# A change to a kernel

A Trainium2 kernel in raw Bass. Each change is traced through the code before it is run; then its result is given, and at the end why.

## The inputs

From the reference program:

~~~python
kernel_name = 'mk_conv_preact_d1_conv_nhwc16_r2_6c1e6b'
_drawn_inputs = setup_inputs
def setup_inputs(seed: int=0):
    np.random.seed(seed)
    _w = jnp.asarray
    def _rec_inputs():
        import jax
        import jax.numpy as jnp
        _gk = jax.random.key(seed)
        x = -0.0002928 + 1 * jax.random.normal(jax.random.fold_in(_gk, 1), (8, 256, 32, 16), jnp.float32)
        return x
    x = _rec_inputs()
    def _L0_conv_setup():
        import jax, jax.numpy as jnp
        import numpy as np
        B, S, C_IN, M = (8, 256, 32, 16)
        C_OUT, N_HEADS = (32, 8)
        C_H = C_OUT * N_HEADS
        def _mv_linear(x, W, b):
            return jnp.einsum('oc,bscm->bsom', W, x) + b[None, None, :, None]
        key = jax.random.key(seed)
        ks = jax.random.split(key, 9)
        scale = 0.02
        return {'x': jax.random.normal(ks[0], (B, S, C_IN, M), dtype=jnp.float32), 'Wq': jax.random.normal(ks[1], (C_H, C_IN), dtype=jnp.float32) * scale, 'bq': jnp.zeros((C_H,), dtype=jnp.float32), 'Wk': jax.random.normal(ks[2], (C_H, C_IN), dtype=jnp.float32) * scale, 'bk': jnp.zeros((C_H,), dtype=jnp.float32), 'Wv': jax.random.normal(ks[3], (C_H, C_IN), dtype=jnp.float32) * scale, 'bv': jnp.zeros((C_H,), dtype=jnp.float32), 'Wo': jax.random.normal(ks[4], (C_OUT, C_H), dtype=jnp.float32) * scale, 'bo': jnp.zeros((C_OUT,), dtype=jnp.float32)}
    _L0_conv_all = _L0_conv_setup()
    _L0_conv_in = {k: v for k, v in _L0_conv_all.items() if k in ('Wq', 'bq', 'Wk', 'bk', 'Wv', 'bv', 'Wo', 'bo')}
    del _L0_conv_all
    return {'x': x, 'L0_conv_Wq': _L0_conv_in['Wq'], 'L0_conv_bq': _L0_conv_in['bq'], 'L0_conv_Wk': _L0_conv_in['Wk'], 'L0_conv_bk': _L0_conv_in['bk'], 'L0_conv_Wv': _L0_conv_in['Wv'], 'L0_conv_bv': _L0_conv_in['bv'], 'L0_conv_Wo': _L0_conv_in['Wo'], 'L0_conv_bo': _L0_conv_in['bo']}
def setup_inputs(seed=0):
    import zlib
    import numpy as np
    out = dict(_drawn_inputs(seed))
    spreads = {'L0_conv_bq': (0.0, 0.388),
     'L0_conv_bk': (0.0, 0.338),
     'L0_conv_bv': (0.0, 0.1),
     'L0_conv_bo': (0.0, 0.1)}
    factors = {'L0_conv_Wq': 8.0, 'L0_conv_Wk': 3.111}
    for name, (base, spread) in spreads.items():
        noise = np.random.default_rng([zlib.crc32(name.encode()), seed]).standard_normal(out[name].shape)
        drawn = base * np.exp(spread * noise) if base else spread * noise
        out[name] = jnp.asarray(drawn.astype(out[name].dtype))
    for name, factor in factors.items():
        out[name] = (out[name] * factor).astype(out[name].dtype)
    return out
~~~

## The kernel

This version passes the check below. Parts that the changes do not touch are left out, as marked.

~~~python
import numpy as np
from contextlib import ExitStack
import concourse.bass as bass
from concourse import mybir
B, S, C, M = 8, 256, 32, 16
CH = 256
G = 8
P = 128
Q = P // C
T = M // Q
SC = S // P
HC = CH // P
PER_GROUP = S * C * (M // G)
EPS = 1e-5
NP = 3
ST = NP * (C + 1)
DIAG = 0
SAME = DIAG + C
MEAN = SAME + P
PICK = MEAN + 2 * P
ONES = PICK + M
LOMASK = ONES + C
OWN = LOMASK + 1
PAIR = OWN + Q
BLO = PAIR + 2
TLO = BLO + 1
PICKT = TLO + 1
NCONST = PICKT + T
ANCHOR = {1: 1, 2: 12, 3: 24, 4: 37, **{j: M * (j - 2) + 3 for j in range(5, B)}}
CHAIN = dict(
    sum_rows=-19, mean=-16, gram=-11, variance=-6, t01_product=0, tb_product=3, t23_product=4,
    sum_groups=-18, read_mean=-15, read_gram=-9, sum_diagonal=-8, read_variance=-5,
    read_t0=1, read_t1=2, read_tb=4, read_t2=5, read_t3=6,
)
NEVER = -1000
HI_FIRST, SPLIT_WQ = 6, 9
EARLY = {
    1: {**CHAIN, **dict(sum_rows=NEVER, mean=NEVER, gram=NEVER, sum_groups=NEVER, read_mean=NEVER, read_gram=NEVER,
                        sum_diagonal=NEVER, variance=-1, read_variance=-1, t23_product=2, tb_product=1,
                        read_t0=0, read_t1=1, read_tb=2, read_t2=3, read_t3=4)},
    2: {**CHAIN, **dict(sum_rows=-11, mean=-9, gram=-7, variance=-4, sum_groups=-11, read_mean=-9,
                        read_gram=-6, sum_diagonal=-5, read_variance=-4)},
    3: {**CHAIN, **dict(sum_rows=-14, mean=-12, gram=-10, sum_groups=-13, read_mean=-11)},
    4: {**CHAIN, **dict(sum_rows=-17, mean=-14, sum_groups=-16, read_mean=-13)},
    5: {**CHAIN, **dict(sum_rows=-18, sum_groups=-17)},
}
OUT = dict(read_acc=3, a_columns=4, read_a=6, weights=12, read_weights=14,
           y01_product=11, read_y01=12, y23_product=15)
OUT_LAST = dict(read_acc=3, a_columns=4, read_a=5, weights=8, read_weights=10,
                y01_product=1, read_y01=3, y23_product=2, read_y23=4,
                y01_second=12, read_y01_second=13, y23_second=13, read_y23_second=14)
def due(step, slot):
    for j, anchor in ANCHOR.items():
        if slot == anchor + EARLY.get(j, CHAIN)[step]:
            return j
    return None
def shape_constants():
# ... lines 58 to 61 left out
    for hf in range(2):
        rows = (p // C) % 2 == hf
        k[rows, MEAN + hf * P:MEAN + (hf + 1) * P] = -1.0 / (PER_GROUP * C)
    for m in range(M):
        k[C * (m % Q) + m // Q, PICK + m] = 1.0
# ... lines 67 to 78 left out
def build(nc, x_rows, x_cols, wq_stack, wq_rep, bq_rep, wk_rep, bk_rep, wv, wo, bv, bo_rep, consts, y_cols):
    f32 = mybir.dt.float32
    f32r = mybir.dt.float32r
    ALU = mybir.AluOpType
    ACT = mybir.ActivationFunctionType
    AX = mybir.AxisListType
    NS = 4
    NE = 2 * Q
    LEAD = 2
    AHEAD = 3
    ctx = ExitStack()
    with ctx:
        def sb(name, shape, dt=f32):
            return ctx.enter_context(nc.sbuf_tensor(name, shape, dt))
        def bank(name):
            return ctx.enter_context(nc.psum_tensor(name, [P, 512], f32))
        def sem(name):
            return ctx.enter_context(nc.semaphore(name))
# ... lines 97 to 105 left out
        bq_rows = sb("bq_rows", [P, T, CH], f32r)
        bk_sb = sb("bk_sb", [P, CH])
        wv_sb = sb("wv_sb", [P, HC, C])
        wo_sb = sb("wo_sb", [P, HC, C])
# ... lines 110 to 116 left out
        xc = sb("xc", [P, SC, M, C + 1])
        xcT = sb("xcT", [P, 2, T, S])
        part = sb("part", [P, G // 2])
        nm = sb("nm", [P, G])
        nm_own = sb("nm_own", [P, T, 2])
        nmT = sb("nmT", [P, B, T])
        gram = sb("gram", [P, T, C + 1])
        gdiag = sb("gdiag", [P, T, C])
        trace = sb("trace", [P, T])
        vare = sb("vare", [P, T])
        rs2 = sb("rs2", [P, T])
        rs = sb("rs", [P, B, T])
        gnorm = sb("gnorm", [P, T, C])
        ssum = sb("ssum", [P, T])
        sblk = sb("sblk", [P, 2, Q, T])
        sblk_first = sb("sblk_first", [P, Q, C // T, T])
        tb_rows = sb("tb_rows", [P, CH])
        tb_hi = sb("tb_hi", [P, CH], f32r)
        tb_st = sb("tb_st", [P, CH], f32r)
        t_sb = sb("t_sb", [P, 2, T + 1, CH])
        t_parts = sb("t_parts", [P, 2, 2, T + 1, CH], f32r)
        stack = sb("stack", [ST, 2, Q, T, CH], f32r)
        negmax = sb("negmax", [P, NS, HC])
        rowsum = sb("rowsum", [P, NE // Q, Q, HC])
        e_sb = sb("e_sb", [P, NE, HC, CH])
        recip = sb("recip", [P, T, Q, HC, C])
# ... lines 143 to 151 left out
        bx = bank("bx")
        by = bank("by")
        bz = bank("bz")
        k_loaded = sem("k_loaded")
        bq_loaded = sem("bq_loaded")
# ... lines 157 to 182 left out
        ssum_done = sem("ssum_done")
        sblk_done = sem("sblk_done")
        t01_mm = sem("t01_mm")
        t23_mm = sem("t23_mm")
        tb_mm = sem("tb_mm")
        t_read = sem("t_read")
# ... lines 189 to 212 left out
        def after(eng, s, count):
            if count > 0:
                eng.wait_ge(s, count)
        def rows_of(eng, j):
            eng.wait_ge(xs_loaded[j], 16)
            return xs[:, j]
        def stat_bank(j):
            return acc if j == 1 else bx
        def t23_bank(j):
            return {0: bx}.get(j, bz)
        def y23_bank(j):
            return bx if j >= B - 3 else bz
# ... lines 225 to 232 left out
        def _(sp):
            def load_rows(j):
                sp.dma_start(xs[:, j], x_rows[j]).then_inc(xs_loaded[j], 16)
            def load_cols(j):
                sp.dma_start(xT[:, j], x_cols[j]).then_inc(xT_loaded[j], 16)
            def stack_up(j):
# ... lines 239 to 241 left out
                def high(q):
                    part = t_parts[C * q:C * q + C, side, 0, None, 0:T, :].to_broadcast([C, 2, T, CH])
                    sp.dma_start(stack[0:2 * C, side, q, :, :].bitcast(f32), part.bitcast(f32)
                                 ).then_inc(stacked[side][q], 16)
                def low(q):
                    sp.dma_start(stack[2 * C:3 * C, side, q, :, :].bitcast(f32),
                                 t_parts[C * q:C * q + C, side, 1, 0:T, :].bitcast(f32)).then_inc(stacked[side][q], 16)
                def bias(part):
                    dst = stack[NP * C:NP * C + 2, side] if part == 0 else stack[NP * C + 2:ST, side]
                    src = t_parts[0:2 * M, side, 0, T, :] if part == 0 else t_parts[0:M, side, 1, T, :]
                    sp.dma_start(dst.bitcast(f32), src.bitcast(f32)).then_inc(bias_stacked[side], 16)
                for q in range(Q):
                    high(q)
# ... lines 255 to 259 left out
            def store(j):
                sp.wait_ge(y01_read, j + 1)
                sp.wait_ge(y23_read, j + 1)
                sp.dma_start(y_cols[j], yb[:, j % 2]).then_inc(y_stored[j % 2], 16)
# ... lines 264 to 285 left out
        def _(pe):
            def sum_rows(j):
                src = rows_of(pe, j)
                dst = stat_bank(j)
                if j == 2:
                    pe.wait_ge(t_read, T)
                if j >= 3:
                    pe.wait_ge(vare_done, j)
                for ch in range(SC):
                    for hf in range(2):
                        k = 2 * ch + hf
                        mm = nc.tensor.matmul(dst[C * k:C * k + C, 0:CH], ones_m,
                                              src[:, ch, 8 * hf:8 * hf + 8, :].rearrange("p m c -> p (m c)"),
                                              start=True, stop=True)
                mm.then_inc(part_mm, 1)
            def mean(j):
                pe.wait_ge(part_done, j + 1)
                dst = stat_bank(j)
                for hf in range(2):
                    mm = nc.tensor.matmul(dst[:, 4 * hf:4 * hf + 4], k_sb[:, MEAN + P * hf:MEAN + P * hf + P],
                                          part[:, :], start=True, stop=True)
                mm.then_inc(mean_mm, 1)
            def gram_of(j):
                pe.wait_ge(mean_done, j + 1)
                pe.wait_ge(centred, j + 1)
                if j < 2:
                    pe.wait_ge(centred_by_dve, j + 1)
                if j == 0:
                    pe.wait_ge(set_zeros, 1)
                dst = stat_bank(j)
                for t in range(T):
                    for ch in range(SC):
                        for q in range(Q):
                            mm = nc.tensor.matmul(dst[C * q:C * q + C, (C + 1) * t:(C + 1) * (t + 1)],
                                                  xc[:, ch, Q * t + q, 0:C], xc[:, ch, Q * t + q, :],
                                                  start=(ch == 0), stop=(ch == SC - 1))
                mm.then_inc(gram_mm, 1)
            def variance(j):
                pe.wait_ge(gram_done, j + 1)
                pe.wait_ge(trace_done, j + 1)
                nc.tensor.matmul(stat_bank(j)[:, 0:T], same_m, trace[:, :], start=True, stop=True).then_inc(var_mm, 1)
            def t_product(j, first, done, dst):
                pe.wait_ge(gnorm_done, j + 1)
                if first == 0:
                    after(pe, t_read, T * j)
                    after(pe, y23_read, j - 4)
                elif dst is bz:
                    pe.wait_ge(t_read, T * j + 2)
                for i in range(2):
                    for q in range(Q):
                        rows = slice(C * q, C * q + C)
                        mm = nc.tensor.matmul(dst[rows, CH * i:CH * i + CH], gnorm[rows, first + i, :],
                                              wk_sb[rows, :], start=True, stop=True)
                mm.then_inc(done, 1)
            def tb_product(j):
                pe.wait_ge(sblk_done, j + 1)
                after(pe, tb_done, j)
                after(pe, a_done, j - 2)
                nc.tensor.matmul(by[0:2 * M, 0:CH], sblk[:, :, :, :].rearrange("p k q t -> p (k q t)"), wk_sb[:, :],
                                 start=True, stop=True).then_inc(tb_mm, 1)
            def tb_product_first():
                pe.wait_ge(sblk_done, 1)
                nc.tensor.matmul(by[:, 0:CH], sblk_first[:, :, :, :].rearrange("p q k t -> p (q k t)"), wk_sb[:, :],
                                 start=True, stop=True).then_inc(tb_mm, 1)
            def score_first(halves):
                for p, h in halves:
                    t, q = p // Q, p % Q
                    pe.wait_ge(t_read, t + 1)
                    after(pe, exped, p - NS + 1)
                    rows = slice(C * q, C * q + C)
                    nc.tensor.matmul(s_bank[p % NS][:, CH * h:CH * h + CH], wq_sb[rows, P * h:P * h + P],
                                     t_sb[rows, 0, t, :], start=True, stop=False)
                for p, h in halves:
                    t, q = p // Q, p % Q
                    rows = slice(C * q, C * q + NP * T)
                    mm = nc.tensor.matmul(s_bank[p % NS][:, CH * h:CH * h + CH], bq_rows[rows, t, P * h:P * h + P],
                                          tb_st[rows, :], start=False, stop=True)
                    if h == HC - 1:
                        mm.then_inc(scores, 1)
            def score(b, p):
                if b == 0:
                    score_first([(p, 1), (p + 1, 0)] if p + 1 < M else [(p, 1)])
                    return
                side = b % 2
                pe.wait_ge(stacked[side][p % Q], 32 * ((b + 1) // 2))
                pe.wait_ge(bias_stacked[side], 32 * ((b + 1) // 2))
                if b == 1 and p == 0:
                    pe.wait_ge(set_dve, 2)
                n = M * b + p
                after(pe, exped, n - NS + 1)
                for h in range(HC):
                    mm = nc.tensor.matmul(s_bank[p % NS][:, CH * h:CH * h + CH], wq_st[:, P * h:P * h + P],
                                          stack[:, side, p % Q, p // Q, :], start=True, stop=True)
                mm.then_inc(scores, 1)
            def column_sums(b, t, h):
                if h == 0:
# ... lines 382 to 390 left out
                if h == HC - 1:
                    mm.then_inc(summed, 1)
            def a_columns(j):
                if j == 0:
                    pe.wait_ge(set_pool, 1)
                pe.wait_ge(acc_read, j + 1)
                pe.wait_ge(tb_done, min(j + 3, B))
                after(pe, beff_done, j)
                for h in range(HC):
                    mm = nc.tensor.matmul(by[:, M * h:M * h + M], a_sb[:, P * h:P * h + P], pick_m,
                                          start=True, stop=True)
                mm.then_inc(a_mm, 1)
            def weights(j):
                pe.wait_ge(ws_done, j + 1)
# ... lines 405 to 410 left out
                for h in range(HC):
                    for q in range(Q):
                        a_q = aT[:, h, :].rearrange("p (t q) -> p t q", q=Q)[:, :, q]
                        mm = nc.tensor.matmul(by[C * q:C * q + C, P:P + T], wobv[:, h, :], a_q,
                                              start=(h == 0), stop=(h == HC - 1))
                mm.then_inc(w_mm, 1)
            def y_product(j, first, done):
                pe.wait_ge(wf_done, j + 1)
                pe.wait_ge(xcT_done, j + 1)
                dst = bz if first == 0 else y23_bank(j)
                pe.wait_ge(t_read, T * (min(j + 5, B) if j < B - 3 else B))
                after(pe, y01_read, j)
                after(pe, y23_read, j)
                if first == 2 and dst is bz:
                    pe.wait_ge(y01_read, j + 1)
                if dst is bx:
                    pe.wait_ge(vare_done, B)
                for i in range(2):
                    for q in range(Q):
                        rows = slice(C * q, C * q + C)
                        mm = nc.tensor.matmul(dst[rows, S * i:S * i + S], wf[rows, j % 2, first + i, :],
                                              xcT[rows, j % 2, first + i, :], start=True, stop=True)
                mm.then_inc(done, 1)
            def element(b):
                last = b == B - 1
                at = OUT_LAST if last else OUT
                for p in range(M):
                    slot = M * b + p
                    if p + AHEAD < M:
                        score(b, p + AHEAD)
                    elif not last:
                        score(b + 1, p + AHEAD - M)
                    if (j := due("sum_rows", slot)) is not None:
                        sum_rows(j)
                    if slot >= Q + 1 and p % Q in (1, 2):
                        n = (slot - Q - 1) // Q
                        column_sums(n // T, n % T, p % Q - 1)
                    if b >= 1 and p == at["a_columns"]:
                        a_columns(b - 1)
                    if (j := due("mean", slot)) is not None:
                        mean(j)
                    if (j := due("t01_product", slot)) is not None:
                        t_product(j, 0, t01_mm, bz)
                    if (j := due("tb_product", slot)) is not None:
                        tb_product(j)
                    if (j := due("t23_product", slot)) is not None:
                        t_product(j, 2, t23_mm, bz)
                    if (j := due("gram", slot)) is not None:
                        gram_of(j)
                    if b >= 1 and p == at["weights"]:
                        weights(b - 1)
                    if b >= 2 and p == at["y01_product"]:
                        y_product(b - 2, 0, y01_mm)
                    if (j := due("variance", slot)) is not None:
                        variance(j)
                    if b >= 2 and p == at["y23_product"]:
                        y_product(b - 2, 2, y23_mm)
                    if last and p == at["y01_second"]:
                        y_product(b - 1, 0, y01_mm)
                    if last and p == at["y23_second"]:
                        y_product(b - 1, 2, y23_mm)
            pe.wait_ge(k_loaded, 16)
            sum_rows(0)
            mean(0)
            sum_rows(1)
            gram_of(0)
            mean(1)
            variance(0)
            pe.wait_ge(w_loaded, 16 * 8)
            t_product(0, 0, t01_mm, bz)
            tb_product_first()
            t_product(0, 2, t23_mm, t23_bank(0))
            pe.wait_ge(bq_done, 1)
            pe.wait_ge(tb_split, 2)
            score_first([(0, 0)])
            score(0, 0)
            gram_of(1)
            for p in range(1, AHEAD):
                score(0, p)
            for b in range(B):
                element(b)
            for h in range(HC):
                column_sums(B - 1, T - 1, h)
            a_columns(B - 1)
            weights(B - 1)
            y_product(B - 1, 0, y01_mm)
            y_product(B - 1, 2, y23_mm)
        @block.vector
        def _(dve):
            def sum_groups(j):
                dve.wait_ge(part_mm, j + 1)
                after(dve, mean_mm, j)
                nc.vector.tensor_reduce(part[:, :], stat_bank(j)[:, 0:CH].rearrange("p (g e) -> p g e", g=G // 2),
                                        op=ALU.add, axis=AX.X).then_inc(part_done, 1)
            def read_mean(j):
                dve.wait_ge(mean_mm, j + 1)
                after(dve, centred, j)
                after(dve, nm_own_done, j)
                nc.vector.tensor_copy(nm[:, :], stat_bank(j)[:, 0:G]).then_inc(mean_done, 1)
            def read_gram(j):
                dve.wait_ge(gram_mm, j + 1)
                after(dve, sblk_done, j)
                nc.vector.tensor_copy(gram[:, :, :].rearrange("p t c -> p (t c)"),
                                      stat_bank(j)[:, 0:T * (C + 1)]).then_inc(gram_done, 1)
            def sum_diagonal(j):
                dve.wait_ge(diag_done, j + 1)
                nc.vector.tensor_reduce(trace[:, :], gdiag[:, :, :], op=ALU.add, axis=AX.X).then_inc(trace_done, 1)
            def read_variance(j):
                dve.wait_ge(var_mm, j + 1)
                after(dve, rs_done, j)
                nc.vector.tensor_scalar(vare[:, :], stat_bank(j)[:, 0:T], EPS, None, ALU.add).then_inc(vare_done, 1)
            def read_t(j, t):
                dve.wait_ge(t01_mm if t < 2 else t23_mm, j + 1)
                dve.wait_ge(ssum_done, j + 1)
                after(dve, parts_done, j - 2)
                if j == 2:
                    dve.wait_ge(scores, M)
                src = bz if t < 2 else t23_bank(j)
                mm = nc.vector.scalar_tensor_tensor(t_sb[:, j % 2, t, :], bk_sb[:, :], ssum[:, t:t + 1],
                                                    src[:, CH * (t % 2):CH * (t % 2) + CH], ALU.mult, ALU.add)
                mm.then_inc(t_read, 1)
            def read_tb(j):
                dve.wait_ge(tb_mm, j + 1)
                after(dve, parts_done, j - 2)
                nc.vector.scalar_tensor_tensor(t_sb[0:2 * M, j % 2, T, :], bk_sb[0:2 * M, :], rows_all[0:2 * M, :],
                                               by[0:2 * M, 0:CH], ALU.mult, ALU.add).then_inc(tb_done, 1)
            def high_part(j):
                dve.wait_ge(t_read, T * (j + 1))
                dve.wait_ge(tb_done, j + 1)
                nc.vector.tensor_copy(t_parts[:, j % 2, 0].rearrange("p t n -> p (t n)"),
                                      t_sb[:, j % 2].rearrange("p t n -> p (t n)")).then_inc(hi_done, 1)
            def maximum(b, p):
                dve.wait_ge(scores, M * b + p + 1)
                nc.vector.tensor_reduce(negmax[:, p % NS, :],
                                        s_bank[p % NS][:, :].rearrange("p (h n) -> p h n", h=HC),
                                        op=ALU.max, axis=AX.X, negate=True).then_inc(maxed, 1)
            def invert(b, t):
                dve.wait_ge(exped, M * b + Q * (t + 1))
                nc.vector.reciprocal(recip[:, t, :, :, t], rowsum[:, t % 2, :, :]).then_inc(inverted, 1)
            def read_acc(j):
                dve.wait_ge(summed, T * (j + 1))
                after(dve, a_mm, j)
                nc.vector.tensor_copy(a_sb[:, :], acc[:, 0:CH]).then_inc(acc_read, 1)
            def read_a(j):
                dve.wait_ge(a_mm, j + 1)
                after(dve, w_mm, j)
                nc.vector.tensor_copy(aT[:, :, :].rearrange("p h m -> p (h m)"),
                                      by[:, 0:HC * M]).then_inc(a_done, 1)
            def read_weights(j):
                dve.wait_ge(w_mm, j + 1)
                dve.wait_ge(rs_done, j + 1)
                after(dve, wf_done, j)
                nc.vector.tensor_tensor(wn[:, :, :], by[:, 0:T * C].rearrange("p (t c) -> p t c", t=T),
                                        rs[:, j, :, None].to_broadcast([P, T, C]), ALU.mult).then_inc(wn_done, 1)
            def read_bias(j):
                dve.wait_ge(w_mm, j + 1)
                dve.wait_ge(mean_cols_done, j + 1)
                after(dve, y01_read, j - 1)
                after(dve, y23_read, j - 1)
                nc.vector.scalar_tensor_tensor(beff[:, j % 2, :], by[:, P:P + T], bo_sb[:, :], nmT[:, j, :],
                                               ALU.add, ALU.subtract).then_inc(beff_done, 1)
            def read_y23(j):
                dve.wait_ge(y23_mm, j + 1)
                dve.wait_ge(beff_done, j + 1)
                after(dve, y_stored[j % 2], 16 * (j // 2))
                nc.vector.tensor_tensor(yb[:, j % 2, 2:4, :],
                                        y23_bank(j)[:, :].rearrange("p (i s) -> p i s", i=2),
                                        beff[:, j % 2, 2:4, None].to_broadcast([P, 2, S]), ALU.add
                                        ).then_inc(y23_read, 1)
            def element(b):
                last = b == B - 1
                at = OUT_LAST if last else OUT
                for p in range(M):
                    slot = M * b + p
                    if p + LEAD < M:
                        maximum(b, p + LEAD)
                    elif not last:
                        maximum(b + 1, p + LEAD - M)
                    if slot >= Q + 1 and p % Q == 1:
                        n = (slot - Q - 1) // Q
                        invert(n // T, n % T)
                    if slot == HI_FIRST:
                        high_part(1)
                    if slot == SPLIT_WQ:
                        split_wq()
                    if b >= 3 and p == 0:
                        read_y23(b - 3)
                    if (j := due("sum_groups", slot)) is not None:
                        sum_groups(j)
                    if b >= 1 and p == at["read_acc"]:
                        read_acc(b - 1)
                    if (j := due("read_t0", slot)) is not None:
                        read_t(j, 0)
                    if (j := due("read_mean", slot)) is not None:
                        read_mean(j)
                    if (j := due("read_t1", slot)) is not None:
                        read_t(j, 1)
                    if b >= 1 and p == at["read_a"]:
                        read_a(b - 1)
                    if (j := due("read_tb", slot)) is not None:
                        read_tb(j)
                    if (j := due("read_t2", slot)) is not None:
                        read_t(j, 2)
                    if (j := due("read_t3", slot)) is not None:
                        read_t(j, 3)
                    if (j := due("read_gram", slot)) is not None:
                        read_gram(j)
                    if (j := due("sum_diagonal", slot)) is not None:
                        sum_diagonal(j)
                    if (j := due("read_variance", slot)) is not None:
                        read_variance(j)
                    if b >= 1 and p == at["read_weights"]:
                        read_weights(b - 1)
                        read_bias(b - 1)
                    if last and p == at["read_y23"]:
                        read_y23(b - 2)
                    if last and p == at["read_y23_second"]:
                        read_y23(b - 1)
            def centre_chunk(j):
                dve.wait_ge(mean_done, j + 1)
                after(dve, gram_mm, j)
                shift = nm[:, :, None, None].to_broadcast([P, G, M // G, C])
                nc.vector.tensor_tensor(xc[:, 0, :, 0:C].rearrange("p (g k) c -> p g k c", g=G),
                                        rows_of(dve, j)[:, 0].rearrange("p (g k) c -> p g k c", g=G), shift, ALU.add
                                        ).then_inc(centred_by_dve, 1)
            def split_wq():
                dve.wait_ge(w_loaded, 16 * 8)
                nc.vector.tensor_copy(wq_hi[:, :], wq_raw[:, :]).then_inc(set_dve, 1)
                dve.wait_ge(set_dve, 1)
                nc.vector.scalar_tensor_tensor(wq_st[:, :], wq_hi[:, :].bitcast(f32),
                                               k_sb[0:ST, LOMASK:LOMASK + 1], wq_raw[:, :], ALU.mult, ALU.add
                                               ).then_inc(set_dve, 1)
            def split_bq():
                dve.wait_ge(bq_loaded, 16)
                nc.vector.tensor_copy(bq_hi[:, :], bq_sb[:, :]).then_inc(bq_split, 1)
                dve.wait_ge(bq_split, 1)
                nc.vector.scalar_tensor_tensor(bq_st[:, :], bq_hi[:, :].bitcast(f32), k_sb[:, BLO:BLO + 1], bq_sb[:, :],
                                               ALU.mult, ALU.add).then_inc(bq_split, 1)
            def diagonal_first():
                dve.wait_ge(gram_mm, 1)
                nc.vector.tensor_tensor(gdiag[:, :, :], bx[:, 0:T * (C + 1)].rearrange("p (t c) -> p t c", t=T)[:, :, 0:C],
                                        diag_m[:, None, :].to_broadcast([P, T, C]), ALU.mult
                                        ).then_inc(diag_done, 1)
            def scaled_first():
                dve.wait_ge(vare_done, 1)
                nc.vector.reciprocal(rs2[:, :], vare[:, :]).then_inc(rs2_done, 1)
                dve.wait_ge(rs2_done, 1)
                nc.vector.tensor_tensor(gnorm[:, :, :], gram[:, :, 0:C], rs2[:, :, None].to_broadcast([P, T, C]),
                                        ALU.mult).then_inc(gnorm_done, 1)
            def read_tb_first():
                dve.wait_ge(tb_mm, 1)
                nc.vector.scalar_tensor_tensor(tb_rows[:, :], bk_sb[:, :], rows_all[:, :], by[:, 0:CH],
                                               ALU.mult, ALU.add).then_inc(tb_done, 1)
                dve.wait_ge(tb_done, 1)
                nc.vector.tensor_copy(tb_hi[:, :], tb_rows[:, :]).then_inc(tb_split, 1)
                dve.wait_ge(tb_split, 1)
                nc.vector.scalar_tensor_tensor(tb_st[:, :], tb_hi[:, :].bitcast(f32), k_sb[:, TLO:TLO + 1], tb_rows[:, :],
                                               ALU.mult, ALU.add).then_inc(tb_split, 1)
            dve.wait_ge(k_loaded, 16)
            sum_groups(0)
            split_bq()
            read_mean(0)
            centre_chunk(0)
            sum_groups(1)
            diagonal_first()
            read_gram(0)
            sum_diagonal(0)
            read_mean(1)
            read_variance(0)
            scaled_first()
            centre_chunk(1)
            dve.wait_ge(w_loaded, 16 * 8)
            dve.wait_ge(set_zeros, 2)
            read_t(0, 0)
            read_tb_first()
            read_t(0, 1)
            read_t(0, 2)
            read_t(0, 3)
            maximum(0, 0)
            read_gram(1)
            sum_diagonal(1)
            maximum(0, 1)
            for b in range(B):
                element(b)
            def scale_wo_last(j):
                dve.wait_ge(a_done, j + 1)
                dve.wait_ge(w_mm, j)
                nc.vector.tensor_tensor(ws[:, :, :, :, :].rearrange("p h t q c -> p h (t q) c"),
                                        wo_sb[:, :, None, :].to_broadcast([P, HC, M, C]),
                                        aT[:, :, :, None].to_broadcast([P, HC, M, C]), ALU.mult
                                        ).then_inc(ws_done, 1)
            def add_identity_last(j):
                dve.wait_ge(wn_done, j + 1)
                nc.vector.tensor_tensor(wf[:, j % 2], wn[:, :, :], diag_m[:, None, :].to_broadcast([P, T, C]),
                                        ALU.add).then_inc(wf_done, 1)
            invert(B - 1, T - 1)
# ... lines 707 to 714 left out
        def _(act):
            def exponentials(b, p):
                n = M * b + p
                act.wait_ge(maxed, n + 1)
                if p % Q == 0:
                    after(act, summed, T * b + p // Q - 1)
                for h in range(HC):
                    last = nc.scalar.activation(e_sb[:, p % NE, h, :], s_bank[p % NS][:, CH * h:CH * h + CH],
                                                ACT.Exp, bias=negmax[:, p % NS, h:h + 1],
                                                accum_out=rowsum[:, p // Q % 2, p % Q, h:h + 1])
                last.then_inc(exped, 1)
            def read_y01(j):
                act.wait_ge(y01_mm, j + 1)
                act.wait_ge(beff_done, j + 1)
                after(act, y_stored[j % 2], 16 * (j // 2))
                for i in range(2):
                    last = nc.scalar.activation(yb[:, j % 2, i, :], bz[:, S * i:S * i + S], ACT.Identity,
                                                bias=beff[:, j % 2, i:i + 1])
                last.then_inc(y01_read, 1)
            def element(b):
                last = b == B - 1
                at = OUT_LAST if last else OUT
                for p in range(M):
                    exponentials(b, p)
                    if b >= 2 and p == at["read_y01"]:
                        read_y01(b - 2)
                    if last and p == at["read_y01_second"]:
                        read_y01(b - 1)
            act.dma_start(k_sb[:, :], consts).then_inc(k_loaded, 16)
            act.dma_start(bq_sb[:, :], bq_rep).then_inc(bq_loaded, 16)
            for dst, src in ((wk_sb, wk_rep), (bk_sb, bk_rep), (wq_sb, wq_rep), (wq_raw, wq_stack),
                             (bv_sb, bv), (bo_sb, bo_rep)):
                act.dma_start(dst[:, :], src).then_inc(w_loaded, 16)
            for dst, src in ((wo_sb, wo), (wv_sb, wv)):
                act.dma_start(dst[:, :, :], src.rearrange("(h p) c -> p h c", p=P)).then_inc(w_loaded, 16)
            nc.scalar.preload_act_table(ACT.Exp)
            for b in range(B):
                element(b)
            read_y01(B - 1)
        @block.gpsimd
        def _(pool):
            def centre_rows(j, chunks=range(SC)):
                pool.wait_ge(mean_done, j + 1)
                src = rows_of(pool, j)
                after(pool, gram_mm, j)
                for ch in chunks:
                    shift = nm[:, :, None, None].to_broadcast([P, G, M // G, C])
                    last = nc.gpsimd.tensor_tensor(
                        xc[:, ch, :, 0:C].rearrange("p (g k) c -> p g k c", g=G),
                        src[:, ch, :, :].rearrange("p (g k) c -> p g k c", g=G), shift, ALU.add)
                last.then_inc(centred, 1)
            def column_means(j):
                after(pool, mean_cols_done, j)
                nc.gpsimd.tensor_tensor(nm_own[:, :, :], nm[:, :].rearrange("p (t k) -> p t k", k=2),
                                        pair_m[:, None, :].to_broadcast([P, T, 2]), ALU.mult).then_inc(nm_own_done, 1)
                pool.wait_ge(nm_own_done, j + 1)
                nc.gpsimd.tensor_tensor(nmT[:, j, :], nm_own[:, :, 0], nm_own[:, :, 1], ALU.add
                                        ).then_inc(mean_cols_done, 1)
            def diagonal(j):
                pool.wait_ge(gram_done, j + 1)
                after(pool, trace_done, j)
                nc.gpsimd.tensor_tensor(gdiag[:, :, :], gram[:, :, 0:C],
                                        diag_m[:, None, :].to_broadcast([P, T, C]), ALU.mult
                                        ).then_inc(diag_done, 1)
            def power(j):
                pool.wait_ge(vare_done, j + 1)
                nc.gpsimd.tensor_tensor(rs[:, j, :], vare[:, :], half[:, :], ALU.pow).then_inc(rs_done, 1)
            def scaled_gram(j):
                pool.wait_ge(rs_done, j + 1)
                nc.gpsimd.tensor_tensor(rs2[:, :], rs[:, j, :], rs[:, j, :], ALU.mult).then_inc(rs2_done, 1)
                pool.wait_ge(rs2_done, j + 1)
                after(pool, t23_mm, j)
                nc.gpsimd.tensor_tensor(gnorm[:, :, :], gram[:, :, 0:C],
                                        rs2[:, :, None].to_broadcast([P, T, C]), ALU.mult).then_inc(gnorm_done, 1)
            def scaled_sums(j):
                pool.wait_ge(rs_done, j + 1)
                after(pool, tb_mm, j)
                after(pool, t_read, T * j)
                nc.gpsimd.tensor_tensor(ssum[:, :], gram[:, :, C], rs[:, j, :], ALU.mult).then_inc(ssum_done, 1)
                pool.wait_ge(ssum_done, j + 1)
                if j == 0:
                    shape = [P, Q, C // T, T]
                    nc.gpsimd.tensor_tensor(sblk_first[:, :, :, :], ssum[:, None, None, :].to_broadcast(shape),
                                            own_m[:, :, None, None].to_broadcast(shape), ALU.mult
                                            ).then_inc(sblk_done, 1)
                    return
                nc.gpsimd.tensor_tensor(sblk[:, :, :, :], ssum[:, None, None, :].to_broadcast([P, 2, Q, T]),
                                        own_m[:, None, :, None].to_broadcast([P, 2, Q, T]), ALU.mult
                                        ).then_inc(sblk_done, 1)
            def high_part(j):
                pool.wait_ge(t_read, T * (j + 1))
                pool.wait_ge(tb_done, j + 1)
                nc.gpsimd.tensor_copy(t_parts[:, j % 2, 0].rearrange("p t n -> p (t n)"),
                                      t_sb[:, j % 2].rearrange("p t n -> p (t n)")).then_inc(hi_done, 1)
            def low_part(j):
                pool.wait_ge(hi_done, j)
                nc.gpsimd.tensor_tensor(t_parts[:, j % 2, 1], t_sb[:, j % 2], t_parts[:, j % 2, 0].bitcast(f32),
                                        ALU.subtract).then_inc(parts_done, 1)
            def centre_cols(j):
                pool.wait_ge(xT_loaded[j], 16)
                pool.wait_ge(mean_cols_done, j + 1)
                after(pool, y23_mm, j - 1)
                nc.gpsimd.tensor_tensor(xcT[:, j % 2], xT[:, j], nmT[:, j, :, None].to_broadcast([P, T, S]), ALU.add
                                        ).then_inc(xcT_done, 1)
            def scale_wo(j):
                pool.wait_ge(a_done, j + 1)
                after(pool, w_mm, j)
                nc.gpsimd.tensor_tensor(ws[:, :, :, :, :].rearrange("p h t q c -> p h (t q) c"),
                                        wo_sb[:, :, None, :].to_broadcast([P, HC, M, C]),
                                        aT[:, :, :, None].to_broadcast([P, HC, M, C]), ALU.mult
                                        ).then_inc(ws_done, 1)
            def add_identity(j):
                pool.wait_ge(wn_done, j + 1)
                after(pool, y23_mm, j - 1)
                nc.gpsimd.tensor_tensor(wf[:, j % 2], wn[:, :, :], diag_m[:, None, :].to_broadcast([P, T, C]),
                                        ALU.add).then_inc(wf_done, 1)
            nc.gpsimd.memset(half[:, :], -0.5)
            nc.gpsimd.memset(rows_all[:, :], float(S))
            nc.gpsimd.memset(t_sb[:, :, T, :], 0.0)
            nc.gpsimd.memset(xc[:, :, :, C:C + 1], 1.0).then_inc(set_zeros, 1)
            nc.gpsimd.memset(recip[:, :, :, :, :], 0.0).then_inc(set_zeros, 1)
            pool.wait_ge(bq_split, 2)
            nc.gpsimd.tensor_tensor(bq_rows[:, :, :], bq_st[:, None, :].bitcast(f32).to_broadcast([P, T, CH]),
                                    k_sb[:, PICKT:PICKT + T, None].to_broadcast([P, T, CH]), ALU.mult
                                    ).then_inc(bq_done, 1)
            centre_rows(0, chunks=(1,))
            column_means(0)
            centre_rows(1, chunks=(1,))
            power(0)
            scaled_sums(0)
            column_means(1)
            diagonal(1)
            power(1)
            scaled_gram(1)
            scaled_sums(1)
            pool.wait_ge(w_loaded, 16 * 8)
            for h in range(HC):
                last = nc.gpsimd.tensor_scalar(wobv[:, h], wo_sb[:, h, :], bv_sb[:, h:h + 1], 0.0, ALU.mult, ALU.add)
            last.then_inc(set_pool, 1)
            centre_rows(2)
            column_means(2)
            diagonal(2)
            low_part(1)
# ... lines 858 to 860 left out
            def element(b):
                if b >= 1:
                    centre_cols(b - 1)
                if b + 3 < B:
                    centre_rows(b + 3)
                    column_means(b + 3)
                if b >= 1:
                    scale_wo(b - 1)
                if b + 3 < B:
                    diagonal(b + 3)
                if b + 2 < B:
                    high_part(b + 2)
                    low_part(b + 2)
                if b + 3 < B:
                    power(b + 3)
                    scaled_gram(b + 3)
                    scaled_sums(b + 3)
                if b >= 1:
                    add_identity(b - 1)
                if b == B - 1:
                    centre_cols(b)
            for b in range(B):
                element(b)
def kernel(x, L0_conv_Wq, L0_conv_bq, L0_conv_Wk, L0_conv_bk, L0_conv_Wv, L0_conv_bv, L0_conv_Wo, L0_conv_bo):
# ... lines 885 to 888 left out
    arrays = {
# ... lines 890 to 899 left out
        "bo_rep": np.tile(bo, Q)[:, None],
# ... lines 901 to 904 left out
    args = [nc.dram_tensor(name, a.shape, mybir.dt.from_np(a.dtype), kind="ExternalInput").ap()
            for name, a in arrays.items()]
    y = nc.dram_tensor("y_cols", (B, P, T, S), mybir.dt.float32, kind="ExternalOutput").ap()
# ... lines 908 to 911 left out
~~~

## The check

Each version is built for the chip and then run in the instruction-level simulator with its race detector on. The run must end, and the outputs must be finite and agree with the reference within bounds. A version can fail by a data race, a semaphore race, a deadlock, NaN or inf, wrong values, a read of memory that it has not written, or a refusal by the build. The simulator fills memory that was never written with NaN and refuses most reads of bytes that still belong to an earlier tile.

## Change 1, to the kernel above

~~~diff
--- before.py
+++ after.py
@@ -26,7 +26,7 @@
 TLO = BLO + 1
 PICKT = TLO + 1
 NCONST = PICKT + T
-ANCHOR = {1: 1, 2: 12, 3: 24, 4: 37, **{j: M * (j - 2) + 3 for j in range(5, B)}}
+ANCHOR = {0: 0, 1: 1, 2: 13, 3: 24, 4: 37, **{j: M * (j - 2) + 3 for j in range(5, B)}}
 CHAIN = dict(
     sum_rows=-19, mean=-16, gram=-11, variance=-6, t01_product=0, tb_product=3, t23_product=4,
     sum_groups=-18, read_mean=-15, read_gram=-9, sum_diagonal=-8, read_variance=-5,
@@ -35,13 +35,14 @@
 NEVER = -1000
 HI_FIRST, SPLIT_WQ = 6, 9
 EARLY = {
-    1: {**CHAIN, **dict(sum_rows=NEVER, mean=NEVER, gram=NEVER, sum_groups=NEVER, read_mean=NEVER, read_gram=NEVER,
-                        sum_diagonal=NEVER, variance=-1, read_variance=-1, t23_product=2, tb_product=1,
-                        read_t0=0, read_t1=1, read_tb=2, read_t2=3, read_t3=4)},
-    2: {**CHAIN, **dict(sum_rows=-11, mean=-9, gram=-7, variance=-4, sum_groups=-11, read_mean=-9,
-                        read_gram=-6, sum_diagonal=-5, read_variance=-4)},
-    3: {**CHAIN, **dict(sum_rows=-14, mean=-12, gram=-10, sum_groups=-13, read_mean=-11)},
-    4: {**CHAIN, **dict(sum_rows=-17, mean=-14, sum_groups=-16, read_mean=-13)},
+    0: {**dict.fromkeys(CHAIN, NEVER), **dict(t23_product=0, read_t2=0, read_t3=1)},
+    1: {**dict.fromkeys(CHAIN, NEVER), **dict(t01_product=0, tb_product=1, t23_product=3,
+                                              read_t0=1, read_t1=2, read_tb=2, read_t2=3, read_t3=4)},
+    2: {**CHAIN, **dict(sum_rows=-11, mean=-9, gram=-6, variance=-4, sum_groups=-11, read_mean=-9,
+                        read_gram=-5, sum_diagonal=-4, read_variance=-3)},
+    3: {**CHAIN, **dict(sum_rows=-13, mean=-11, gram=-9, variance=-5, sum_groups=-12, read_mean=-10,
+                        read_gram=-7, sum_diagonal=-6, read_variance=-4)},
+    4: {**CHAIN, **dict(sum_rows=-16, mean=-13, gram=-10, sum_groups=-15, read_mean=-12, read_gram=-8, sum_diagonal=-7)},
     5: {**CHAIN, **dict(sum_rows=-18, sum_groups=-17)},
 }
 OUT = dict(read_acc=3, a_columns=4, read_a=6, weights=12, read_weights=14,
@@ -126,8 +127,8 @@
         vare = sb("vare", [P, T])
         rs2 = sb("rs2", [P, T])
         rs = sb("rs", [P, B, T])
-        gnorm = sb("gnorm", [P, T, C])
-        ssum = sb("ssum", [P, T])
+        gnorm = sb("gnorm", [P, 2, T, C])
+        ssum = sb("ssum", [P, 2, T])
         sblk = sb("sblk", [P, 2, Q, T])
         sblk_first = sb("sblk_first", [P, Q, C // T, T])
         tb_rows = sb("tb_rows", [P, CH])
@@ -327,14 +328,14 @@
             def t_product(j, first, done, dst):
                 pe.wait_ge(gnorm_done, j + 1)
                 if first == 0:
-                    after(pe, t_read, T * j)
+                    after(pe, t_read, 2 if j == 1 else T * j)
                     after(pe, y23_read, j - 4)
                 elif dst is bz:
                     pe.wait_ge(t_read, T * j + 2)
                 for i in range(2):
                     for q in range(Q):
                         rows = slice(C * q, C * q + C)
-                        mm = nc.tensor.matmul(dst[rows, CH * i:CH * i + CH], gnorm[rows, first + i, :],
+                        mm = nc.tensor.matmul(dst[rows, CH * i:CH * i + CH], gnorm[rows, j % 2, first + i, :],
                                               wk_sb[rows, :], start=True, stop=True)
                 mm.then_inc(done, 1)
             def tb_product(j):
@@ -454,7 +455,7 @@
                     if (j := due("tb_product", slot)) is not None:
                         tb_product(j)
                     if (j := due("t23_product", slot)) is not None:
-                        t_product(j, 2, t23_mm, bz)
+                        t_product(j, 2, t23_mm, t23_bank(j))
                     if (j := due("gram", slot)) is not None:
                         gram_of(j)
                     if b >= 1 and p == at["weights"]:
@@ -479,14 +480,14 @@
             pe.wait_ge(w_loaded, 16 * 8)
             t_product(0, 0, t01_mm, bz)
             tb_product_first()
-            t_product(0, 2, t23_mm, t23_bank(0))
+            gram_of(1)
             pe.wait_ge(bq_done, 1)
             pe.wait_ge(tb_split, 2)
             score_first([(0, 0)])
             score(0, 0)
-            gram_of(1)
-            for p in range(1, AHEAD):
-                score(0, p)
+            score(0, 1)
+            variance(1)
+            score(0, 2)
             for b in range(B):
                 element(b)
             for h in range(HC):
@@ -526,7 +527,7 @@
                 if j == 2:
                     dve.wait_ge(scores, M)
                 src = bz if t < 2 else t23_bank(j)
-                mm = nc.vector.scalar_tensor_tensor(t_sb[:, j % 2, t, :], bk_sb[:, :], ssum[:, t:t + 1],
+                mm = nc.vector.scalar_tensor_tensor(t_sb[:, j % 2, t, :], bk_sb[:, :], ssum[:, j % 2, t:t + 1],
                                                     src[:, CH * (t % 2):CH * (t % 2) + CH], ALU.mult, ALU.add)
                 mm.then_inc(t_read, 1)
             def read_tb(j):
@@ -655,7 +656,7 @@
                 dve.wait_ge(vare_done, 1)
                 nc.vector.reciprocal(rs2[:, :], vare[:, :]).then_inc(rs2_done, 1)
                 dve.wait_ge(rs2_done, 1)
-                nc.vector.tensor_tensor(gnorm[:, :, :], gram[:, :, 0:C], rs2[:, :, None].to_broadcast([P, T, C]),
+                nc.vector.tensor_tensor(gnorm[:, 0], gram[:, :, 0:C], rs2[:, :, None].to_broadcast([P, T, C]),
                                         ALU.mult).then_inc(gnorm_done, 1)
             def read_tb_first():
                 dve.wait_ge(tb_mm, 1)
@@ -683,12 +684,11 @@
             dve.wait_ge(set_zeros, 2)
             read_t(0, 0)
             read_tb_first()
+            read_gram(1)
             read_t(0, 1)
-            read_t(0, 2)
-            read_t(0, 3)
+            sum_diagonal(1)
             maximum(0, 0)
-            read_gram(1)
-            sum_diagonal(1)
+            read_variance(1)
             maximum(0, 1)
             for b in range(B):
                 element(b)
@@ -783,22 +783,22 @@
                 pool.wait_ge(rs_done, j + 1)
                 nc.gpsimd.tensor_tensor(rs2[:, :], rs[:, j, :], rs[:, j, :], ALU.mult).then_inc(rs2_done, 1)
                 pool.wait_ge(rs2_done, j + 1)
-                after(pool, t23_mm, j)
-                nc.gpsimd.tensor_tensor(gnorm[:, :, :], gram[:, :, 0:C],
+                after(pool, t23_mm, j - 1)
+                nc.gpsimd.tensor_tensor(gnorm[:, j % 2], gram[:, :, 0:C],
                                         rs2[:, :, None].to_broadcast([P, T, C]), ALU.mult).then_inc(gnorm_done, 1)
             def scaled_sums(j):
                 pool.wait_ge(rs_done, j + 1)
                 after(pool, tb_mm, j)
-                after(pool, t_read, T * j)
-                nc.gpsimd.tensor_tensor(ssum[:, :], gram[:, :, C], rs[:, j, :], ALU.mult).then_inc(ssum_done, 1)
+                after(pool, t_read, T * (j - 1))
+                nc.gpsimd.tensor_tensor(ssum[:, j % 2], gram[:, :, C], rs[:, j, :], ALU.mult).then_inc(ssum_done, 1)
                 pool.wait_ge(ssum_done, j + 1)
                 if j == 0:
                     shape = [P, Q, C // T, T]
-                    nc.gpsimd.tensor_tensor(sblk_first[:, :, :, :], ssum[:, None, None, :].to_broadcast(shape),
+                    nc.gpsimd.tensor_tensor(sblk_first[:, :, :, :], ssum[:, j % 2, None, None, :].to_broadcast(shape),
                                             own_m[:, :, None, None].to_broadcast(shape), ALU.mult
                                             ).then_inc(sblk_done, 1)
                     return
-                nc.gpsimd.tensor_tensor(sblk[:, :, :, :], ssum[:, None, None, :].to_broadcast([P, 2, Q, T]),
+                nc.gpsimd.tensor_tensor(sblk[:, :, :, :], ssum[:, j % 2, None, None, :].to_broadcast([P, 2, Q, T]),
                                         own_m[:, None, :, None].to_broadcast([P, 2, Q, T]), ALU.mult
                                         ).then_inc(sblk_done, 1)
             def high_part(j):
@@ -833,12 +833,12 @@
             nc.gpsimd.memset(t_sb[:, :, T, :], 0.0)
             nc.gpsimd.memset(xc[:, :, :, C:C + 1], 1.0).then_inc(set_zeros, 1)
             nc.gpsimd.memset(recip[:, :, :, :, :], 0.0).then_inc(set_zeros, 1)
+            centre_rows(0, chunks=(1,))
+            column_means(0)
             pool.wait_ge(bq_split, 2)
             nc.gpsimd.tensor_tensor(bq_rows[:, :, :], bq_st[:, None, :].bitcast(f32).to_broadcast([P, T, CH]),
                                     k_sb[:, PICKT:PICKT + T, None].to_broadcast([P, T, CH]), ALU.mult
                                     ).then_inc(bq_done, 1)
-            centre_rows(0, chunks=(1,))
-            column_means(0)
             centre_rows(1, chunks=(1,))
             power(0)
             scaled_sums(0)
~~~

### Trace

1. Hunks, in order.
 - ANCHOR gains 0:0, and 2 moves from 12 to 13.
 - EARLY gains row 0, and rows 1 to 4 get new offsets.
 - `gnorm` becomes [P,2,T,C] and `ssum` [P,2,T], which adds 528 bytes per partition.
 - `t_product`: for j=1 the first half waits `t_read` 2 instead of 4, and it reads `gnorm[rows, j % 2, ...]`.
 - In the slot loop, t23 goes to `t23_bank(j)`.
 - PE prologue: `t_product(0, 2, ...)` leaves, `gram_of(1)` moves up, and `variance(1)` joins after `score(0, 1)`.
 - DVE: `read_t` and `scaled_first` index the new dimension. The prologue loses `read_t(0,2)` and `read_t(0,3)`, moves `read_gram(1)` and `sum_diagonal(1)`, and gains `read_variance(1)`.
 - Pool: `scaled_gram` waits `t23_mm` j-1 and `scaled_sums` waits `t_read` 4(j-1). The bq_rows product moves behind `centre_rows(0)` and `column_means(0)`.

2. Is any step lost because `due` returns one j per slot, or run twice? Slots worked out by hand:
 - t23_product: 0 at 0, 1 at 4, 2 at 17, 3 at 28, 4 at 41, 5 at 55.
 - t01_product: 1, 13, 24, 37, 51 for j=1 to 5. tb_product: 2, 16, 27, 40.
 - read_t2: 0, 4, 18, 29. read_t3: 1, 5, 19, 30. read_t0: 2, 14, 25. read_t1: 3, 15, 26.
 - sum_rows: 2, 11, 21, 33, 48 for j=2 to 6. mean: 4, 13, 24, 35. gram: 7, 15, 27, 40. variance: 9, 19, 31, 45.
 - read_mean: 4, 14, 25. read_gram: 8, 17, 29. sum_diagonal: 9, 18, 30. read_variance: 10, 20, 32.
 No slot repeats within a step. `dict.fromkeys(CHAIN, NEVER)` covers every other key, and the prologue supplies the missing steps of j=0 and j=1 once each.

3. Does `t_read` still count in the order its waits assume? On DVE: (0,0) and (0,1) in the prologue, (0,2) at slot 0, (0,3) at slot 1, then (1,0) at 2, (1,1) at 3, (1,2) at 4, (1,3) at 5. So 2 means bz's t01(0) has been read, which is what `t_product(1,0)` needs to overwrite bz. 4 means bx has been read, which `sum_rows(2)` waits for at slot 2. `t_product(1,2)` waits 6, which is (1,1). `score_first` needs 3 for pair 8, issued by PE at slot 4, and (0,2) is third. All agree.

4. Prologue progress. PE `gram_of(1)` needs `mean_done` 2, `centred` 2 and `centred_by_dve` 2. DVE issues `read_mean(1)` and `centre_chunk(1)` before `read_t(0,0)`. Pool's `centre_rows(1)` follows the bq product, whose `bq_split` 2 DVE produces before `read_mean(0)`. `read_gram(1)` waits `gram_mm` 2 and `sblk_done` 1; `scaled_sums(0)` depends on `power(0)` and hence on `read_variance(0)`, which DVE issues earlier. PE then emits scores for pairs 0 and 1 once `tb_split` reaches 2, which `read_tb_first` supplies before `read_gram(1)`. `variance(1)` waits `gram_done` 2 and `trace_done` 2; `sum_diagonal(1)` precedes `maximum(0, 0)` and needs only Pool's `diagonal(1)`. `read_variance(1)` follows `maximum(0,0)`, whose score PE issued before `variance(1)`. No cycle.

5. Slot 0 on PE: `score(0,3)` includes pair 4 and so needs `t_read` 2 and `exped` 1, both supplied by DVE prologue work. Then `t_product(0,2)` writes bx. Could bx still hold the variance? `gnorm_done` 1 follows `vare_done` 1 in `scaled_first`, so it has been read. DVE `read_t(0,2)` waits `t23_mm` 1, and DVE needs nothing later from PE at that point.

6. `gnorm_done` is raised by DVE first and by Pool afterwards. The old `after(pool, t23_mm, j)` that held Pool back for j=1 is now empty: are the two increments still ordered? `t_product(0,0)` waits `gnorm_done` 1 on PE. `variance(1)` comes later on that queue, its `var_mm` 2 frees `read_variance(1)`, `vare_done` 2 frees `power(1)`, and `scaled_gram(1)` follows. So the first increment precedes the second. The same chain orders `rs2_done` and Pool's overwrite of `rs2`.

7. Is double buffering covered by the looser waits? `gnorm[:, j % 2]` was last read by t23(j-2), which is `t23_mm` j-1; the t01 product lies before it, and the Trainium skill's TensorE page states that matmuls complete in program order. `ssum[:, j % 2]` was last read by `read_t(j-2, 3)`, which is `t_read` 4(j-1). For j=2 that is 4, j=3 gives 8, and j=7 gives 24. The sblk readers are covered by `tb_mm` j, and `sblk` itself is still single but keeps that wait.

8. `gram` stays single. `read_gram(2)` at slot 8 waits `sblk_done` 2; `scaled_gram(1)` has finished too, since DVE's earlier `read_t(1,0)` needed t01(1), which waited `gnorm_done` 2. For j=3, slot 17, `read_t(2,0)` at slot 14 gives the same; for j=4, slot 29, slot 25 does. `trace` before `sum_diagonal(2)`: `var_mm` 2 was observed by `read_variance(1)`.

9. acc now carries `variance(1)` earlier. `column_sums` begins at slot 5, and its waits are partly left out. PE itself waits `gnorm_done` 2 at slot 1, which implies `vare_done` 2, so acc has been read before any column sum.

10. Later slots. `sum_rows(3)` at slot 11 waits `vare_done` 3 from DVE slot 10, and `variance(2)` at slot 9 waits `trace_done` 3 from DVE slot 9; DVE slot 10 needs `score(0,12)`, issued earlier in PE slot 9. `sum_rows(4)` at 21 waits slot 20, and `sum_rows(5)` at 33 waits slot 32. `read_t(2,0)` at 14 wants `scores` 16, issued at PE slot 12. `a_columns(0)` at 20 waits `tb_done` 3, met at DVE slot 17. `high_part(1)` at slot 6 follows (1,3) at slot 5. Pool's `scale_wo(0)` sits after `centre_rows(4)`, which needs slot 25, before `weights(0)` at 28; the middle of `weights` is left out and its anchors are unchanged.

11. Operands: `gnorm[:, 0]` is [P,T,C], `ssum[:, j % 2, t:t + 1]` is [P,1], and `ssum[:, j % 2, None, None, :]` broadcasts to both shapes. The Pool operands are all in SBUF. `column_means(0)` reads `pair_m` before the bq wait, but `mean_done` 1 comes from DVE after its `k_loaded` wait. Growth is half a KiB.

12. No fault was found. The riskiest new access is `t_product(1, 0)` overwriting bz at slot 1 with (0,2) and (0,3) still unread; it is closed by `after(pe, t_read, 2 if j == 1 else T * j)` together with t23(0) living in bx. The forecast is a pass, with the left-out lines as the remaining doubt.

Verdict before the run: it passes the check (chance of passing: 90 in 100).

### Result

The version passed the check. It also gave the right result on a Trainium2 chip.

## Why change 1 passed

A near version failed with a data race:

~~~text
PsumBankConflict: PSUM bank conflict (core 0): PE WRITE(bx) and the earlier DVE READ(bx) both use PSUM bank 5, partitions 0-31, and nothing orders them: the earlier instruction is DVE instruction #29 and engine PE is only synchronized with DVE instructions through #28.
[cut]
~~~

From that version to this one:

~~~diff
--- before.py
+++ after.py
@@ -37,6 +37,6 @@
 EARLY = {
     0: {**dict.fromkeys(CHAIN, NEVER), **dict(t23_product=0, read_t2=0, read_t3=1)},
-    1: {**dict.fromkeys(CHAIN, NEVER), **dict(t01_product=0, tb_product=1, t23_product=2,
-                                              read_t0=0, read_t1=1, read_tb=2, read_t2=3, read_t3=4)},
+    1: {**dict.fromkeys(CHAIN, NEVER), **dict(t01_product=0, tb_product=1, t23_product=3,
+                                              read_t0=1, read_t1=2, read_tb=2, read_t2=3, read_t3=4)},
     2: {**CHAIN, **dict(sum_rows=-11, mean=-9, gram=-6, variance=-4, sum_groups=-11, read_mean=-9,
                         read_gram=-5, sum_diagonal=-4, read_variance=-3)},
~~~

The change runs t23(0) at slot 0 and reads its two halves from bx in slots 0 and 1, while `sum_rows(2)` overwrites bx at PE slot 2. What guards bx is a count: `if j == 2: pe.wait_ge(t_read, T)`. A count of 4 means that (0,3) has been read only if (0,3) is the fourth `read_t` on DVE. The line `read_t0=1, read_t1=2` makes it so: with anchor 1 they fall in slots 2 and 3, so the order is (0,0), (0,1), (0,2), (0,3), (1,0).

The near version has `read_t0=0`, slot 1. There `read_t0` is coded ahead of `read_t3`, so the order becomes (0,2), (1,0), (0,3), and the fourth increment is (1,0). `sum_rows(2)` may then start with (0,3) still reading bx. The message fits: PE writes bx, DVE #29 reads it, and PE is synchronized only through #28. Likely #28 is `read_t(1, 0)` and #29 `read_t(0, 3)`; the message does not name the steps.

The rule that an unordered pair of two engines on one bank and 32-partition quadrant conflicts comes from the message and the Trainium skill's PSUM page; the count comes from the code. Moving `t23_product` from 2 to 3 puts t23(1) at slot 4, after `read_t(1, 1)` at slot 3; its wait for 6 already orders that pair.

The trace in hindsight. Step 3 decided it: it lists the `t_read` order and ties 4 to bx and `sum_rows(2)`, exactly what the near version breaks. Step 12 names the bz overwrite as riskiest, but the near run failed on bx.

Step 5 is false in "both supplied by DVE prologue work": `t_read` 2 comes from DVE, but `exped` 1 is raised by the scalar engine in `exponentials`, after `maximum(0, 0)`. Its conclusion stands, since that instruction needs only pair 0.

Recounted and right: the slots of step 2, the counts of steps 3, 7 and 10, and the 528 bytes. Steps 9 and 10 touch the left-out parts of `column_sums` and `weights`; the pass settles those doubts for the checker, and the chip run gave the right result.

To carry over. When reads that share one counting semaphore are rescheduled, list the increments in issue order, including the code order inside one slot, and check that each wait's count still means the read it protects.
